# A change to a kernel

A Trainium2 kernel in Tile for eight cores. Each change is traced through the code before it is run; then its result is given, and at the end why.

## The inputs

From the reference program:

~~~python
kernel_name = 'mk_macaron_d1_jaxref_r4_f77b80'
~~~

The reference program's inputs, by name, type and shape, before any split over the cores:

~~~text
L0_attn_x: bfloat16 [2, 4096, 256]
L0_attn_Wq: bfloat16 [256, 256]
L0_attn_bq: bfloat16 [256]
L0_attn_Wk: bfloat16 [256, 256]
L0_attn_bk: bfloat16 [256]
L0_attn_Wv: bfloat16 [256, 256]
L0_attn_bv: bfloat16 [256]
L0_attn_Wo: bfloat16 [256, 256]
L0_attn_bo: bfloat16 [256]
L0_ffn_mix_kernel: bfloat16 [3, 256]
L0_ffn_W1: bfloat16 [9, 256, 64]
L0_ffn_b1: bfloat16 [9, 64]
L0_ffn_W2: bfloat16 [9, 64, 256]
L0_ffn_b2: bfloat16 [9, 256]
L0_ffn_Wo1: bfloat16 [256, 64]
L0_ffn_bo1: bfloat16 [64]
L0_ffn_Wo2: bfloat16 [64, 9]
L0_ffn_bo2: bfloat16 [9]
L0_ffn_gamma: bfloat16 [256]
L0_ffn_beta: bfloat16 [256]
~~~

## The kernel

This version passes the check below. Lines that stand in the diff are not repeated here, as marked.

~~~python
import concourse.bass as bass
from concourse import mybir
from concourse.libnrt import PhysicalAddress, get_dma_mask_from_physical, logical_to_physical_core_id
BF = mybir.dt.bfloat16
F32 = mybir.dt.float32
F16 = mybir.dt.float16
I32 = mybir.dt.int32
ACT = mybir.ActivationFunctionType
# ... lines 9 to 15 stand in the diff
    lg = arm.logical
    return logical_to_physical_core_id(lg - lg % 8 + dst_rank, 0, trn_type="TRN2")
def _masks(arm, ranks, n=4):
    taken = 0
    res = []
    for rk in ranks:
        pd = _peer(arm, rk)
        free = get_dma_mask_from_physical(arm.pa.phys, pd) & ~taken
        m = [e for e in range(16) if free >> e & 1][:n]
        assert len(m) == n, (rk, m)
        mask = sum(1 << e for e in m)
        taken |= mask
        res.append((mask, PhysicalAddress.from_phys(pd)))
    return res
# ... lines 30 to 52 stand in the diff
    D = nc.sync
    def ct(shape, dt, name):
        return cst.tile(shape, dt, name=name)
    warm = ct([1, 1], F32, "warm")
    V.memset(warm[:], 0.0)
    S.activation(warm[:], warm[:], ACT.Tanh)
    pid = nc.partition_id()
    b = (pid >> 2).with_bounds(min_val=0, max_val=1)
    r = (pid & 3).with_bounds(min_val=0, max_val=3)
    xsb = ct([128, 8, 256], BF, "xsb")
    xv = x[:, :, :].rearrange("b (j r p) d -> p b j r d", r=4, p=128)
    hx = ct([16, 256], BF, "hx")
    xc = x[:, :, :].rearrange("b (c q) d -> (b c) q d", q=512)
    def load_x(lo, hi):
        D.dma_start(out=xsb[:, lo:hi, :], in_=xv[:, bass.ds(b, 1), lo:hi, bass.ds(r, 1), :])
    kmb = ct([128, 3, 2], BF, "kmb")
    w1 = ct([128, 2, 640], BF, "w1")
    wo2b = ct([65, 9], BF, "wo2b")
    bo1b = ct([64, 1], BF, "bo1b")
    w2 = ct([128, 5, 256], BF, "w2")
    b1b = ct([128, 5], BF, "b1b")
    b2b = ct([9, 256], BF, "b2b")
    gb = ct([128, 2, 256], BF, "gb")
    bob = ct([128, 256], BF, "bob")
    wq = ct([128, 2, 256], BF, "wq")
    wkx = ct([128, 2, 257], BF, "wkx")
    bqb = ct([128, 2], BF, "bqb")
    wv = ct([128, 2, 256], BF, "wv")
    wo = ct([128, 2, 256], BF, "wo")
    bvb = ct([128, 2], BF, "bvb")
    A = nc.scalar
    W1 = ins["L0_ffn_W1"]
    W2 = ins["L0_ffn_W2"]
    B1i = ins["L0_ffn_b1"]
    bc = lambda t: t.rearrange("(o d) -> o d", o=1).broadcast_to([128, 256])
    A.dma_start(out=kmb[:], in_=ins["L0_ffn_mix_kernel"].rearrange("t (h f) -> f t h", h=2))
    load_x(0, 2)
    A.dma_start(out=w1[:, :, 512:576], in_=ins["L0_ffn_Wo1"].rearrange("(h f) m -> f h m", h=2))
    A.dma_start(out=w1[:, :, 576:640], in_=W1[8].rearrange("(h f) m -> f h m", h=2))
    for h in range(2):
        A.dma_start(out=w1[:, h, 0:512].rearrange("f (p m) -> f p m", p=8), in_=W1[0:8, h * 128:(h + 1) * 128, :].rearrange("p f m -> f p m"))
    ql = ((r * 128 + 511) & 511).with_bounds(min_val=0, max_val=511)
    qr = ((r * 128 + 128) & 511).with_bounds(min_val=0, max_val=511)
    c0 = b * 8
    cl = (c0 + ((r + 3) >> 2)).with_bounds(min_val=0, max_val=9)
    cr = (c0 + ((r + 1) >> 2)).with_bounds(min_val=0, max_val=9)
    D.dma_start(out=hx[1:8, :], in_=xc[bass.ds(cl, 7), bass.ds(ql, 1), :])
    D.dma_start(out=hx[8:15, :], in_=xc[bass.ds(cr, 7), bass.ds(qr, 1), :])
    D.dma_start(out=hx[0:1, :], in_=xc[bass.ds(c0, 1), bass.ds(ql, 1), :])
    D.dma_start(out=hx[15:16, :], in_=xc[bass.ds(c0 + 7, 1), bass.ds(qr, 1), :])
    D.dma_start(out=bo1b[:], in_=ins["L0_ffn_bo1"].rearrange("(m o) -> m o", o=1))
    D.dma_start(out=wo2b[0:64, :], in_=ins["L0_ffn_Wo2"][:, :])
    D.dma_start(out=wo2b[64:65, :], in_=ins["L0_ffn_bo2"].rearrange("(o p) -> o p", o=1))
    load_x(2, 4)
    D.dma_start(out=w2[:, 0:4, :], in_=W2[0:8].rearrange("(c t) m d -> (t m) c d", t=2))
    D.dma_start(out=w2[64:128, 4, :], in_=W2[8])
    load_x(4, 8)
    D.dma_start(out=b1b[0:64, 0:4], in_=B1i[0:8].rearrange("(c t) m -> t m c", t=2)[0])
    D.dma_start(out=b1b[64:128, 0:4], in_=B1i[0:8].rearrange("(c t) m -> t m c", t=2)[1])
    D.dma_start(out=b1b[64:128, 4:5], in_=B1i[8:9].rearrange("p m -> m p"))
    D.dma_start(out=b2b[:], in_=ins["L0_ffn_b2"][:, :])
    D.dma_start(out=gb[:, 0, :], in_=bc(ins["L0_ffn_gamma"]))
    D.dma_start(out=gb[:, 1, :], in_=bc(ins["L0_ffn_beta"]))
    D.dma_start(out=wv[:], in_=ins["L0_attn_Wv"].rearrange("(h k) e -> k h e", h=2))
    D.dma_start(out=wo[:], in_=ins["L0_attn_Wo"].rearrange("(h k) e -> k h e", h=2))
    D.dma_start(out=wq[:], in_=ins["L0_attn_Wq"].rearrange("(h k) e -> k h e", h=2))
    D.dma_start(out=wkx[:, :, 0:256], in_=ins["L0_attn_Wk"].rearrange("(h k) e -> k h e", h=2))
    D.dma_start(out=wkx[:, :, 256:257], in_=ins["L0_attn_bk"].rearrange("(h k o) -> k h o", h=2, o=1))
    D.dma_start(out=bqb[:], in_=ins["L0_attn_bq"].rearrange("(h k) -> k h", h=2))
    D.dma_start(out=bvb[:], in_=ins["L0_attn_bv"].rearrange("(h k) -> k h", h=2))
    D.dma_start(out=bob[:], in_=bc(ins["L0_attn_bo"]))
    onb = ct([128, 128], BF, "onb")
    V.memset(onb[:], 1.0)
    idb = ct([128, 128], BF, "idb")
    idh = ct([128, 128], F16, "idh")
    G.affine_select(out=idb[:], in_=onb[:], pattern=[[-1, 128]], compare_op=OP.is_equal, fill=0.0, base=0, channel_multiplier=1)
    V.tensor_copy(idh[:], idb[:])
    mhalf = ct([128, 8], F32, "mhalf")
    V.memset(mhalf[:], -0.5)
    vt = ct([16, 4], F32, "vt")
    V.memset(vt[:], 1.0)
    G.affine_select(out=vt[:], in_=vt[:], pattern=[[100, 4]], compare_op=OP.not_equal, fill=0.0, base=0, channel_multiplier=1)
    G.affine_select(out=vt[:], in_=vt[:], pattern=[[100, 4]], compare_op=OP.not_equal, fill=0.0, base=-315, channel_multiplier=1)
    valid = ct([16, 1], F32, "valid")
    V.tensor_copy(valid[:], vt[:, bass.ds(r, 1)])
    ramp = ct([128, 9], F32, "ramp")
    for p in range(9):
        V.memset(ramp[:, p:p + 1], 9.0 - p)
    kmf = ct([128, 6], F32, "kmf")
    V.tensor_copy(kmf[:], kmb[:].rearrange("f t h -> f (t h)"))
# ... lines 143 to 154 stand in the diff
    bh = ct([128, 256], F32, "bh")
    xT = ct([128, 2, 8, 130], F16, "xT")
    xT2 = ct([128, 2, 8, 130], F16, "xT2")
    hL = ct([128, 9, 2], F16, "hL")
# ... lines 159 to 165 stand in the diff
    rall = ct([128, 8, 8], F32, "rall")
# ... lines 167 to 185 stand in the diff
        for kt in range(4):
            G.tensor_copy(msk[:, kt, :], stair[:, bass.ds((r + (3 - kt)) * 128, 128)])
    def pt(shape, dt=F32, name="w"):
        return psw.tile(shape, dt, name=name, tag="w")
    def ln_stats(srcs, parts, name, plus=0.0):
        n = len(srcs)
        mv = wk.tile([128, n, 2], F32, name=name + "mv", tag="mv", bufs=16)
        for i, s in enumerate(srcs):
            st = wk.tile([128, 6], F32, name=name + "st", tag="st", bufs=16)
            V.bn_stats(st[:parts], s)
            V.bn_aggr(mv[:parts, i, :], st[:parts])
        rs = wk.tile([128, n], F32, name=name + "rs", tag="rs", bufs=16)
        V.tensor_scalar(rs[:parts], mv[:parts, :, 1], EPS, None, op0=OP.add)
        G.tensor_tensor(rs[:parts], rs[:parts], mhalf[:parts, :n], op=OP.pow)
        if plus is None:
            return rs, mv
        nb = wk.tile([128, n], F32, name=name + "nb", tag="nb", bufs=16)
        V.scalar_tensor_tensor(nb[:parts], mv[:parts, :, 0], -1.0, rs[:parts], op0=OP.mult, op1=OP.mult)
        if plus:
            V.tensor_scalar(nb[:parts], nb[:parts], plus, None, op0=OP.add)
        return rs, nb
    def halo1():
        rs, nb = ln_stats([hx[:]], 16, "h")
        xlh = wk.tile([16, 256], F16, name="xlh", tag="xlh")
        V.tensor_scalar(nb[:16], nb[:16], valid[:], None, op0=OP.mult)
        V.tensor_scalar(rs[:16], rs[:16], valid[:], None, op0=OP.mult)
        G.tensor_scalar(xlh[:], hx[:], rs[:16, 0:1], nb[:16, 0:1], op0=OP.mult, op1=OP.add)
        ph = pt([128, 2, 16], F16, "ph")
        for h in range(2):
            T.transpose(ph[:, h, :], xlh[:, h * 128:(h + 1) * 128], idh[:16, :16])
# ... lines 216 to 301 stand in the diff
    cst_row = ct([128, 256], F32, "crow")
    def fold0():
        bsm = ct([9, 256], F32, "bsm")
        B1 = ct([128, 45], BF, "B1")
        V.memset(B1[:], 0.0)
        V.tensor_copy(B1[0:64, 0:44:11], b1b[0:64, 0:4])
        V.tensor_copy(B1[64:128, 1:45:11], b1b[64:128, 0:4])
        V.tensor_copy(B1[64:128, 44:45], b1b[64:128, 4:5])
        pb = pt([9, 256], F32, "pb")
        for c in range(5):
# ... lines 312 to 320 stand in the diff
            for d in range(2):
                T.transpose(pw[:, v, d, :], wo[:, d, v * 128:(v + 1) * 128], idb[:])
        woT = ct([128, 2, 256], BF, "woT")
        S.copy(woT[:], pw[:].rearrange("p v d c -> p v (d c)"))
        pv = pt([128, 2, 256], F32, "pv")
        for e in range(2):
# ... lines 327 to 333 stand in the diff
        for v in range(2):
            T.matmul(pr[:], lhsT=bvb[:, v:v + 1].broadcast_to([128, 128]), rhs=woT[:, v, :], start=v == 0, stop=False)
# ... lines 336 to 342 stand in the diff
            for k in range(2):
                T.matmul(pa[:], lhsT=wq[:, k, e * 128:(e + 1) * 128], rhs=wkx[:, k, :], start=k == 0, stop=k == 1)
            V.tensor_reduce(sA[:, e:e + 1], pa[:, 0:256], axis=AX.X, op=OP.add)
# ... lines 346 to 352 stand in the diff
        V.memset(onf[:], 1.0)
        V.tensor_reduce(rk[:], wkx[:, :, 0:256], axis=AX.X, op=OP.add)
        V.tensor_tensor(rk[:], wkx[:, :, 256], rk[:], op=OP.subtract)
        V.tensor_tensor(gk[:], rk[:], bqb[:], op=OP.mult)
        pq = pt([128, 8], F32, "pq")
        for k in range(2):
            T.matmul(pq[:, 0:1], lhsT=onf[:], rhs=gk[:, k:k + 1], start=k == 0, stop=k == 1)
        for d in range(2):
            for k in range(2):
                T.matmul(pq[:, 1 + d:2 + d], lhsT=wkx[:, k, d * 128:(d + 1) * 128], rhs=bqb[:, k:k + 1], start=k == 0, stop=k == 1)
            for k in range(2):
                T.matmul(pq[:, 3 + d:4 + d], lhsT=Aw[:, k, d * 128:(d + 1) * 128], rhs=onb[:, 0:1], start=k == 0, stop=k == 1)
        g0 = ct([128, 1], F32, "g0")
        V.tensor_scalar(g0[:], pq[:, 0:1], 1.0 / 256, None, op0=OP.mult)
# ... lines 367 to 523 stand in the diff
        V.tensor_scalar(ok[:], rall[:].rearrange("p r j -> p (r j)"), 1e-30, None, op0=OP.is_gt)
        V.tensor_reduce(okm[:], ok[:], axis=AX.X, op=OP.min)
        pf = pt([1, 1], F32, "pf")
        T.matmul(pf[:], lhsT=okm[:], rhs=onb[:, 0:1], start=True, stop=True)
        fl = ct([1, 1], I32, "fl")
        V.tensor_copy(fl[:], pf[:])
# ... lines 530 to 545 stand in the diff
                nb = (b * 4 + ((r + off) & 3)).with_bounds(min_val=0, max_val=7)
# ... lines 547 to 558 stand in the diff
    p = pt([128, 4, 128], BF, "pmq")
    for kt in range(4):
        T.transpose(p[:, kt, :], msk[:, kt, :], idb[:])
    V.tensor_copy(mq[:], p[:])
    def scores(j, u):
# ... lines 564 to 570 stand in the diff
            V.tensor_tensor(a[:], a[:], mq[:].rearrange("p k q -> p (k q)"), op=OP.mult)
        return a
    for j in range(8):
        nm = wk.tile([128, 9], F32, name="nm", tag="nm")
        for u in range(j + 1):
            a = scores(j, u)
            V.tensor_reduce(nm[:, u:u + 1], a[:], axis=AX.X, op=OP.max)
        V.tensor_reduce(nm[:, 8:9], nm[:, 0:j + 1], axis=AX.X, op=OP.max)
        V.tensor_scalar(nm[:, 8:9], nm[:, 8:9], -1.0, None, op0=OP.mult)
        O = pso.tile([128, 257], F32, name="O", tag="O")
        for u in range(j + 1):
            a = scores(j, u)
            P = ppool.tile([128, 512], BF, name="P", tag="P")
            S.activation(P[:], a[:], ACT.Exp, bias=nm[:, 8:9])
            if u == j:
                V.tensor_tensor(P[:], P[:], mq[:].rearrange("p k q -> p (k q)"), op=OP.mult)
            pp = pt([128, 4, 128], BF, "pp")
            for n in range(4):
                T.transpose(pp[:, n, :], P[:, n * 128:(n + 1) * 128], idb[:])
            PT = ppool.tile([128, 4, 128], BF, name="PT", tag="PT", bufs=2)
            V.tensor_copy(PT[:], pp[:])
            for n in range(4):
                T.matmul(O[:], lhsT=PT[:, n, :], rhs=vslice(4 * u + n), start=u == 0 and n == 0, stop=u == j and n == 3)
        rl = wk.tile([128, 1], F32, name="rl", tag="rl")
        V.reciprocal(rl[:], O[:, 256:257])
        V.scalar_tensor_tensor(x2[:, j, :], O[:, 0:256], rl[:], x1[:, j, :], op0=OP.mult, op1=OP.add)
~~~

## The check

Each version is built for the chip and then run in the instruction-level simulator with its race detector on. The run must end, and the outputs must be finite and agree with the reference within bounds. A version can fail by a data race, a semaphore race, a deadlock, NaN or inf, wrong values, a read of memory that it has not written, or a refusal by the build. The simulator fills memory that was never written with NaN and refuses most reads of bytes that still belong to an earlier tile. Tile gives a tile its slot at its first write; tiles of one tag take their slots in the order in which the code first writes them, while other ready work may be reordered; a deadlock over slots is found when the kernel is built.

## Change 1, to the kernel above

~~~diff
--- before.py
+++ after.py
@@ -9,7 +9,7 @@
 OP = mybir.AluOpType
 AX = mybir.AxisListType
 EPS = 1e-5
-LCOL = 512 + 2 * 257
+LCOL = 256 + 257
 def input_shard_spec():
     return {}
 def _peer(arm, dst_rank):
@@ -30,23 +30,26 @@
 def kernel(tc, ins, outs):
     nc = tc.nc
     with tc.sbuf_pool(name="cst", bufs=1) as cst, \
-            tc.sbuf_pool(name="wk", bufs=3) as wk, \
+            tc.sbuf_pool(name="wk", bufs=4) as wk, \
             tc.sbuf_pool(name="pp", bufs=4) as ppool, \
             tc.psum_pool(name="ps", bufs=4) as psw, \
-            tc.psum_pool(name="po", bufs=2) as pso:
+            tc.psum_pool(name="po", bufs=1) as pso:
         _body(tc, nc, ins, outs[0], cst, wk, ppool, psw, pso)
 def _merge(items):
     import heapq
     q = []
-    for n, (start, pace, gen) in enumerate(items):
-        heapq.heappush(q, (start, n, pace, gen))
+    for n, (start, gen) in enumerate(items):
+        heapq.heappush(q, (start, n, gen))
     while q:
-        t, n, pace, gen = heapq.heappop(q)
+        t, n, gen = heapq.heappop(q)
         try:
-            next(gen)
+            d = next(gen)
         except StopIteration:
             continue
-        heapq.heappush(q, (t + pace, n, pace, gen))
+        heapq.heappush(q, (t + (1.0 if d is None else d), n, gen))
+def _drain(gen):
+    for _ in gen:
+        pass
 def _body(tc, nc, ins, out, cst, wk, ppool, psw, pso):
     x = ins["L0_attn_x"]
     V, S, G, T = nc.vector, nc.scalar, nc.gpsimd, nc.tensor
@@ -143,12 +146,12 @@
     dg = ct([128, 6, 128], BF, "dg")
     for i in range(6):
         V.tensor_scalar(dg[:, i, :], idb[:], kmf[:, i:i + 1], None, op0=OP.mult)
-    t32 = [ct([128, 256], F32, f"t32{i}") for i in range(2)]
-    hkb = [ct([128, 2, 640], BF, f"hkb{i}") for i in range(2)]
-    for i in range(2):
+    t32 = [ct([128, 128], F32, f"t32{i}") for i in range(4)]
+    hkb = [ct([128, 640], BF, f"hkb{i}") for i in range(4)]
+    for i in range(4):
         V.memset(t32[i][64:128, :], 0.0)
         V.memset(t32[i][64:65, :], 1.0)
-        V.memset(hkb[i][:, :, 512:576], 0.0)
+        V.memset(hkb[i][:, 512:576], 0.0)
     wo2 = ct([128, 9], F32, "wo2")
     bo1 = ct([64, 1], F32, "bo1")
     gh = ct([128, 256], BF, "gh")
@@ -159,7 +162,7 @@
     hR = ct([128, 9, 2], F16, "hR")
     V.memset(hL[:], 0.0)
     V.memset(hR[:], 0.0)
-    edge = [ct([128, 2, 2, 2], F16, f"edge{g}") for g in range(4)]
+    edge = [ct([128, 2, 2], F16, f"edge{g}") for g in range(8)]
     x1 = ct([128, 8, 256], F32, "x1")
     x2 = ct([128, 8, 256], F32, "x2")
     rla = ct([128, 8], F32, "rla")
@@ -167,19 +170,24 @@
     stair = ct([128, 896], BF, "stair")
     msk = ct([128, 4, 128], BF, "msk")
     eall = ct([128, 8, 32], F16, "eall")
-    mine = [ct([128, LCOL], BF, f"mine{i}") for i in range(4)]
-    every = [ct([128, 4, LCOL], BF, f"every{i}") for i in range(4)]
-    qT = [ct([128, 2, 256], BF, f"qT{i}") for i in range(4)]
-    osb = [ct([128, 2, 256], BF, f"osb{i}") for i in range(4)]
-    orx = [ct([128, 8, 512], BF, f"orx{i}") for i in range(4)]
-    orx2 = [nc.dram_tensor(f"orx2_{i}", [128, 8, 512], BF) for i in range(4)]
+    mine = [ct([128, LCOL], BF, f"mine{i}") for i in range(8)]
+    every = [ct([128, 4, LCOL], BF, f"every{i}") for i in range(8)]
+    qT = [ct([128, 2, 128], BF, f"qT{i}") for i in range(8)]
+    osb = [ct([128, 256], BF, f"osb{i}") for i in range(8)]
+    orx = [ct([128, 8, 256], BF, f"orx{i}") for i in range(8)]
+    orx2 = [nc.dram_tensor(f"orx2_{i}", [128, 8, 256], BF) for i in range(8)]
+    crowR = ct([128, 256], BF, "crowR")
     def consts2():
         V.memset(w2[0:64, 4, :], 0.0)
-        for g in range(4):
-            V.memset(mine[g][:, 512:].rearrange("p (s c) -> p s c", s=2)[:, :, 256:257], 1.0)
+        V.memset(crowR[:], 0.0)
+        for g in range(8):
+            V.memset(mine[g][:, 512:513], 1.0)
         V.memset(wo2[:], 0.0)
+    def consts2b():
         V.tensor_copy(wo2[0:65, :], wo2b[:])
         V.tensor_copy(bo1[:], bo1b[:])
+        V.tensor_scalar(bh[:], gb[:, 1, :], 0.5, None, op0=OP.mult)
+        V.tensor_scalar(gh[:], gb[:, 0, :], 0.5, None, op0=OP.mult)
     def consts3():
         V.memset(stair[:], 1.0)
         G.affine_select(out=stair[:], in_=stair[:], pattern=[[1, 896]], compare_op=OP.is_ge, fill=0.0, base=-384, channel_multiplier=-1)
@@ -216,86 +224,72 @@
         V.tensor_copy(xT[:, :, :, 0], ph[:, :, 0:8])
         V.tensor_copy(xT[:, :, :, 129], ph[:, :, 8:16])
     xlns = {}
-    def ffn_a(g, src, xTt, which):
-        rs, nb = ln_stats([src(2 * g + i) for i in range(2)], 128, f"a{which}")
-        xln = wk.tile([128, 2, 256], F16, name="xln", tag=f"xln{min(which, 2)}", bufs=4)
-        for i in range(2):
-            G.tensor_scalar(xln[:, i, :], src(2 * g + i), rs[:, i:i + 1], nb[:, i:i + 1], op0=OP.mult, op1=OP.add)
-        xlns[which, g] = xln
-        yield
-        p = pt([128, 2, 2, 128], F16, "ptr")
+    def ffn_a(j, src, which):
+        rs, nb = ln_stats([src], 128, f"a{which}")
+        yield 0.9
+        xln = wk.tile([128, 256], F16, name="xln", tag=f"xln{min(which, 2)}", bufs=8)
+        G.tensor_scalar(xln[:], src, rs[:, 0:1], nb[:, 0:1], op0=OP.mult, op1=OP.add)
+        xlns[which, j] = xln
+    def ffn_t(j, xTt, which):
+        xln = xlns[which, j]
+        p = pt([128, 2, 128], F16, "ptr")
         for h in range(2):
-            for i in range(2):
-                T.transpose(p[:, h, i, :], xln[:, i, h * 128:(h + 1) * 128], idh[:])
-        S.copy(xTt[:, :, 2 * g:2 * g + 2, 1:129], p[:])
+            T.transpose(p[:, h, :], xln[:, h * 128:(h + 1) * 128], idh[:])
+        S.copy(xTt[:, :, j, 1:129], p[:])
         if which >= 2:
-            V.tensor_copy(edge[g][:].rearrange("p e s h -> p h s e"), p[:, :, :, 0:128:127])
-    def ffn_b(g, xTt, which, fin):
-        par = g % 2
-        xln = xlns[which, g]
-        pm = pt([128, 2, 256], F32, "pm")
+            V.tensor_copy(edge[j][:].rearrange("p e h -> p h e"), p[:, :, 0:128:127])
+    def ffn_b(j, xTt, which, src, dst):
+        par = j % 4
+        xln = xlns[which, j]
+        pm = pt([128, 2, 128], F32, "pm")
         for h in range(2):
             for t in range(3):
-                T.matmul(pm[:, h, :], lhsT=dg[:, t * 2 + h, :], rhs=xTt[:, h, 2 * g:2 * g + 2, t:t + 128], start=t == 0, stop=t == 2)
-        xm = wk.tile([128, 2, 256], F16, name="xm", tag="xm")
+                T.matmul(pm[:, h, :], lhsT=dg[:, t * 2 + h, :], rhs=xTt[:, h, j, t:t + 128], start=t == 0, stop=t == 2)
+        xm = wk.tile([128, 2, 128], F16, name="xm", tag="xm")
         S.copy(xm[:], pm[:])
-        yield
+        yield 1.2
         p4 = pt([128, 512], F32, "p4")
         for h in range(2):
-            T.matmul(p4[:, 0:256], lhsT=w1[:, h, 512:640], rhs=xm[:, h, :], start=h == 0, stop=h == 1)
-        S.activation(t32[par][0:64, :], p4[0:64, 0:256], ACT.Tanh, bias=bo1[:])
-        p8 = p4[:, 288:416].rearrange("p (i c) -> p i c", i=2)
-        hs = []
-        for i in range(2):
-            hp = pt([128, 512], F32, "hp")
-            hs.append(hp)
-            for h in range(2):
-                T.matmul(hp[:], lhsT=xm[:, h, i * 128:(i + 1) * 128], rhs=w1[:, h, 0:512], start=h == 0, stop=h == 1)
-        for i in range(2):
-            for h in range(2):
-                T.matmul(p8[:, i, :], lhsT=xm[:, h, i * 128:(i + 1) * 128], rhs=w1[:, h, 576:640], start=h == 0, stop=h == 1)
-        for i in range(2):
-            T.matmul(p4[:, 256 + 16 * i:265 + 16 * i], lhsT=t32[par][:, i * 128:(i + 1) * 128], rhs=wo2[:], start=True, stop=True)
-        sc = p4[:, 256:288].rearrange("p (i c) -> p i c", i=2)[:, :, 0:9]
-        yield
-        mx = wk.tile([128, 2], F32, name="mx", tag="mx", bufs=6)
-        eq = wk.tile([128, 2, 9], F32, name="eq", tag="eq", bufs=6)
-        V.tensor_reduce(mx[:], sc, axis=AX.X, op=OP.max)
-        for i in range(2):
-            V.scalar_tensor_tensor(eq[:, i, :], sc[:, i, :], mx[:, i:i + 1], ramp[:], op0=OP.is_equal, op1=OP.mult)
-        mx2 = wk.tile([128, 2], F32, name="mx2", tag="mx2", bufs=6)
-        V.tensor_reduce(mx2[:], eq[:], axis=AX.X, op=OP.max)
+            T.matmul(p4[:, 0:128], lhsT=w1[:, h, 512:640], rhs=xm[:, h, :], start=h == 0, stop=h == 1)
+        S.activation(t32[par][0:64, :], p4[0:64, 0:128], ACT.Tanh, bias=bo1[:])
+        yield 0.9
+        xb = wk.tile([128, 256], F32, name="xb", tag="xb")
+        G.tensor_tensor(xb[:], src, bh[:], op=OP.add)
+        sc = p4[:, 128:137]
+        T.matmul(sc, lhsT=t32[par][:], rhs=wo2[:], start=True, stop=True)
+        p8 = p4[:, 144:208]
+        for h in range(2):
+            T.matmul(p8, lhsT=xm[:, h, :], rhs=w1[:, h, 576:640], start=h == 0, stop=h == 1)
+        hp = psw.tile([128, 512], F32, name="hp", tag="s", bufs=3)
+        for h in range(2):
+            T.matmul(hp[:], lhsT=xm[:, h, :], rhs=w1[:, h, 0:512], start=h == 0, stop=h == 1)
+        mx = wk.tile([128, 2], F32, name="mx", tag="mx")
+        eq = wk.tile([128, 9], F32, name="eq", tag="eq")
+        V.tensor_reduce(mx[:, 0:1], sc, axis=AX.X, op=OP.max)
+        V.scalar_tensor_tensor(eq[:], sc, mx[:, 0:1], ramp[:], op0=OP.is_equal, op1=OP.mult)
+        V.tensor_reduce(mx[:, 1:2], eq[:], axis=AX.X, op=OP.max)
         hk = hkb[par]
-        V.tensor_tensor(hk[:, :, 512:521], eq[:], mx2[:].unsqueeze(2).broadcast_to([128, 2, 9]), op=OP.is_equal)
-        V.tensor_tensor(hk[:, :, 576:640], p8, hk[:, :, 520:521].broadcast_to([128, 2, 64]), op=OP.mult)
-        for i in range(2):
-            V.tensor_tensor(hk[:, i, 0:512].rearrange("p (c m) -> p c m", c=8), hs[i][:].rearrange("p (c m) -> p c m", c=8),
-                            hk[:, i, 512:520].unsqueeze(2).broadcast_to([128, 8, 64]), op=OP.mult)
-        yield
-        hm = wk.tile([128, 2, 5, 128], BF, name="hm", tag="hm", bufs=2)
-        for i in range(2):
-            pk = pt([128, 5, 128], BF, "pk")
-            for c in range(5):
-                T.transpose(pk[:, c, :], hk[:, i, c * 128:(c + 1) * 128], idb[:])
-            S.copy(hm[:, i], pk[:])
-        yield
-        pc = pt([128, 2, 256], F32, "pc")
-        for i in range(2):
-            T.matmul(pc[:, i, :], lhsT=idh[:], rhs=xln[:, i, :], start=True, stop=False)
-            for c in range(5):
-                T.matmul(pc[:, i, :], lhsT=hm[:, i, c, :], rhs=w2[:, c, :], start=False, stop=c == 4)
-        rs, mv = ln_stats([pc[:, i, :] for i in range(2)], 128, f"b{which}", None)
-        t2 = wk.tile([128, 2, 256], F32, name="t2", tag="t2")
-        for i in range(2):
-            V.scalar_tensor_tensor(t2[:, i, :], pc[:, i, :], mv[:, i, 0:1], gh[:], op0=OP.subtract, op1=OP.mult)
-        yield
-        for i in range(2):
-            xb = wk.tile([128, 256], F32, name="xb", tag="xb")
-            src, dst = fin(2 * g + i)
-            G.tensor_tensor(xb[:], src, bh[:], op=OP.add)
-            V.scalar_tensor_tensor(dst, t2[:, i, :], rs[:, i:i + 1], xb[:], op0=OP.mult, op1=OP.add)
-    fin1 = lambda j: (xsb[:, j, :], x1[:, j, :])
-    fin2 = lambda j: (x2[:, j, :], osb[j // 2][:, j % 2, :])
+        V.tensor_scalar(hk[:, 512:521], eq[:], mx[:, 1:2], None, op0=OP.is_equal)
+        yield 1.0
+        V.tensor_tensor(hk[:, 0:512].rearrange("p (c m) -> p c m", c=8), hp[:].rearrange("p (c m) -> p c m", c=8),
+                        hk[:, 512:520].unsqueeze(2).broadcast_to([128, 8, 64]), op=OP.mult)
+        V.tensor_tensor(hk[:, 576:640], p8, hk[:, 520:521].broadcast_to([128, 64]), op=OP.mult)
+        yield 1.0
+        hm = wk.tile([128, 5, 128], BF, name="hm", tag="hm")
+        pk = pt([128, 5, 128], BF, "pk")
+        for c in range(5):
+            T.transpose(pk[:, c, :], hk[:, c * 128:(c + 1) * 128], idb[:])
+        S.copy(hm[:], pk[:])
+        yield 1.2
+        pc = pt([128, 256], F32, "pc")
+        T.matmul(pc[:], lhsT=idh[:], rhs=xln[:], start=True, stop=False)
+        for c in range(5):
+            T.matmul(pc[:], lhsT=hm[:, c, :], rhs=w2[:, c, :], start=False, stop=c == 4)
+        rs, mv = ln_stats([pc[:]], 128, f"b{which}", None)
+        t2 = wk.tile([128, 256], F32, name="t2", tag="t2")
+        V.scalar_tensor_tensor(t2[:], pc[:], mv[:, 0, 0:1], gh[:], op0=OP.subtract, op1=OP.mult)
+        yield 2.2
+        V.scalar_tensor_tensor(dst, t2[:], rs[:, 0:1], xb[:], op0=OP.mult, op1=OP.add)
     Aw = ct([128, 2, 256], BF, "Aw")
     wvo = ct([128, 2, 256], BF, "wvo")
     cq = ct([128, 2], F32, "cq")
@@ -312,9 +306,7 @@
             T.matmul(pb[:], lhsT=B1[:, c * 9:(c + 1) * 9], rhs=w2[:, c, :], start=c == 0, stop=c == 4)
         V.tensor_copy(bsm[:], b2b[:])
         V.tensor_tensor(w2[0:9, 4, :], pb[:], bsm[:], op=OP.add)
-        yield
-        V.tensor_scalar(gh[:], gb[:, 0, :], 0.5, None, op0=OP.mult)
-        V.tensor_scalar(bh[:], gb[:, 1, :], 0.5, None, op0=OP.mult)
+        yield 0.0
     def fold():
         pw = pt([128, 2, 2, 128], BF, "pw")
         for v in range(2):
@@ -327,7 +319,7 @@
             for v in range(2):
                 T.matmul(pv[:, e, :], lhsT=wv[:, v, e * 128:(e + 1) * 128], rhs=woT[:, v, :], start=v == 0, stop=v == 1)
         S.copy(wvo[:], pv[:])
-        yield
+        yield 1.0
         nob = ct([128, 128], BF, "nob")
         V.memset(nob[:], -1.0)
         pr = pt([128, 256], F32, "pr")
@@ -336,7 +328,11 @@
         for e in range(2):
             T.matmul(pr[:], lhsT=nob[:], rhs=wvo[:, e, :], start=False, stop=e == 1)
         V.tensor_tensor(cst_row[:], pr[:], bob[:], op=OP.add)
-        yield
+        hi = ct([128, 256], BF, "hi")
+        V.tensor_copy(hi[:], cst_row[:])
+        V.tensor_copy(crowR[0:1, :], hi[0:1, :])
+        V.tensor_tensor(crowR[32:33, :], cst_row[32:33, :], hi[32:33, :], op=OP.subtract)
+        yield 1.0
         sA = ct([128, 2], F32, "sA")
         for e in range(2):
             pa = pt([128, 257], F32, "pa")
@@ -346,7 +342,7 @@
             V.tensor_tensor(sA[:, e:e + 1], pa[:, 256:257], sA[:, e:e + 1], op=OP.subtract)
             V.tensor_scalar(sA[:, e:e + 1], sA[:, e:e + 1], 1.0 / 256, None, op0=OP.mult)
             V.tensor_scalar(Aw[:, e, :], pa[:, 0:256], sA[:, e:e + 1], 1.0 / 16, op0=OP.add, op1=OP.mult)
-        yield
+        yield 1.0
         rk = ct([128, 2], F32, "rk")
         gk = ct([128, 2], F32, "gk")
         onf = ct([128, 128], F32, "onf")
@@ -367,157 +363,147 @@
         V.tensor_scalar(cq[:], pq[:, 1:3], g0[:], 1.0 / 16, op0=OP.add, op1=OP.mult)
         V.tensor_tensor(cq[:], cq[:], pq[:, 3:5], op=OP.subtract)
     def kslice(kt, h):
-        sl, rr = kt // 4, kt % 4
-        o = h * 256 + (sl % 2) * 128
-        return every[sl // 2][:, rr, o:o + 128]
+        return every[kt // 4][:, kt % 4, h * 128:(h + 1) * 128]
     def vslice(kt):
-        sl, rr = kt // 4, kt % 4
-        o = 512 + (sl % 2) * 257
-        return every[sl // 2][:, rr, o:o + 257]
+        return every[kt // 4][:, kt % 4, 256:513]
     ov = out[:, :, :].rearrange("b (j r p) d -> b p r j d", r=4, p=128)
     with tc.collective(replica_groups=[list(range(8))],
-                       shared_outs=[hL[:], hR[:], rall[:], eall[:]] + [e[:] for e in every] + [o[:] for o in orx + orx2], sems=18) as cc:
-        kvsem, edsem, osem = cc.sems[0:4], cc.sems[4:8], cc.sems[8:12]
-        fsem, e2sem, o2sem = cc.sems[12], cc.sems[13], cc.sems[14:18]
-        def proj(g):
-            rs, nb = ln_stats([x1[:, 2 * g + i, :] for i in range(2)], 128, "p", 1.0)
-            y = wk.tile([128, 2, 256], BF, name="y", tag="y")
-            for i in range(2):
-                G.tensor_scalar(y[:, i, :], x1[:, 2 * g + i, :], rs[:, i:i + 1], nb[:, i:i + 1], op0=OP.mult, op1=OP.add)
-            yield
-            p = pt([128, 2, 2, 128], BF, "pty")
+                       shared_outs=[hL[:], hR[:], rall[:], eall[:]] + [e[:] for e in every] + [o[:] for o in orx + orx2], sems=27) as cc:
+        kvsem, edsem, osem = cc.sems[0:8], cc.sems[8:16], cc.sems[16:24]
+        fsem, e2sem, o2sem = cc.sems[24], cc.sems[25], cc.sems[26]
+        def proj(j):
+            rs, nb = ln_stats([x1[:, j, :]], 128, "p", 1.0)
+            y = wk.tile([128, 256], BF, name="y", tag="y")
+            S.activation(y[:], x1[:, j, :], ACT.Identity, bias=nb[:, 0:1], scale=rs[:, 0:1])
+            yield 2.0
+            p = pt([128, 2, 128], BF, "pty")
             for h in range(2):
-                for i in range(2):
-                    T.transpose(p[:, h, i, :], y[:, i, h * 128:(h + 1) * 128], idb[:])
-            m = mine[g]
-            yT = m[:, 0:512].rearrange("p (h t) -> p h t", h=2)
-            S.copy(m[:, 0:512], p[:].rearrange("p h i t -> p (h i t)"))
-            yield
-            pv = pt([128, 2, 256], F32, "pvv")
-            for i in range(2):
+                T.transpose(p[:, h, :], y[:, h * 128:(h + 1) * 128], idb[:])
+            m = mine[j]
+            yT = m[:, 0:256].rearrange("p (h t) -> p h t", h=2)
+            S.copy(m[:, 0:256], p[:].rearrange("p h t -> p (h t)"))
+            yield 0.7
+            pv = pt([128, 256], F32, "pvv")
+            T.matmul(pv[:], lhsT=onb[:], rhs=crowR[:], start=True, stop=False)
+            for e in range(2):
+                T.matmul(pv[:], lhsT=yT[:, e, :], rhs=wvo[:, e, :], start=False, stop=e == 1)
+            S.copy(m[:, 256:512], pv[:])
+            yield 0.3
+            pq = pt([128, 2, 128], F32, "pqq")
+            for d in range(2):
                 for e in range(2):
-                    T.matmul(pv[:, i, :], lhsT=yT[:, e, i * 128:(i + 1) * 128], rhs=wvo[:, e, :], start=e == 0, stop=e == 1)
-            S.copy(m[:, 512:].rearrange("p (s c) -> p s c", s=2)[:, :, 0:256], pv[:])
+                    T.matmul(pq[:, d, :], lhsT=Aw[:, e, d * 128:(d + 1) * 128], rhs=yT[:, e, :], start=e == 0, stop=e == 1)
+                S.activation(qT[j][:, d, :], pq[:, d, :], ACT.Identity, bias=cq[:, d:d + 1])
+            yield 0.6
             for arm in tc.SwitchCoreId([mybir.EngineType.Pool], n=128):
                 rank = arm.logical % 8
                 base = rank - rank % 4
                 tr = []
                 for mask, pa in _masks(arm, [base + i for i in range(4)]):
-                    tr.append(bass.RemoteDMATransfer(dma_engine_mask=mask, srcs=[m[:]], dsts=[bass.Dst(every[g][:, rank % 4, :], rid=pa.rid, pnc=pa.pnc, write_sem=kvsem[g].sem)], alu_op=bass.HOSTGEN_ALU_COPY))
+                    tr.append(bass.RemoteDMATransfer(dma_engine_mask=mask, srcs=[m[:]], dsts=[bass.Dst(every[j][:, rank % 4, :], rid=pa.rid, pnc=pa.pnc, write_sem=kvsem[j].sem)], alu_op=bass.HOSTGEN_ALU_COPY))
                 cc.remote_dma_fused(tr)
-            yield
-            pq = pt([128, 2, 256], F32, "pqq")
-            for d in range(2):
-                for e in range(2):
-                    T.matmul(pq[:, d, :], lhsT=Aw[:, e, d * 128:(d + 1) * 128], rhs=yT[:, e, :], start=e == 0, stop=e == 1)
-                S.activation(qT[g][:, d, :], pq[:, d, :], ACT.Identity, bias=cq[:, d:d + 1])
-            for i in range(2):
-                G.tensor_tensor(x1[:, 2 * g + i, :], x1[:, 2 * g + i, :], cst_row[:], op=OP.add)
-        def attn(g):
-            cc.wait_inc(kvsem[g], 16, acquire=[every[g][:]], expected_ns=5000)
-            O = [pso.tile([128, 257], F32, name="O", tag="O") for _ in range(2)]
-            nk = [8 * g + 4, 8 * g + 8]
-            units = [(list(range(2 * i, 2 * i + 2)), True) for i in range(4 * g + 2)] + [(list(range(8 * g + 4, 8 * g + 8)), False)]
-            def soft(n_u, kts, both):
-                w = 256 if both else 128
-                s = psw.tile([128, 512], F32, name="s", tag="s", bufs=2)
-                for n, kt in enumerate(kts):
+        n_soft = [0]
+        def attn(j, pace):
+            cc.wait_inc(kvsem[j], 16, acquire=[every[j][:]], expected_ns=4000)
+            O = pso.tile([128, 257], F32, name="O", tag="O")
+            def soft(u):
+                s = psw.tile([128, 512], F32, name="s", tag="s", bufs=3)
+                for n in range(4):
                     for h in range(2):
-                        T.matmul(s[:, n * w:(n + 1) * w], lhsT=kslice(kt, h), rhs=qT[g][:, h, 256 - w:256], start=h == 0, stop=h == 1)
+                        T.matmul(s[:, n * 128:(n + 1) * 128], lhsT=kslice(4 * u + n, h), rhs=qT[j][:, h, :], start=h == 0, stop=h == 1)
                 a = ppool.tile([128, 512], F32, name="a", tag="a")
-                if n_u % 4 == 3:
+                n_soft[0] += 1
+                if n_soft[0] % 4 == 3:
                     S.activation(a[:], s[:], ACT.Abs)
                 else:
                     V.tensor_scalar(a[:].bitcast(I32), s[:].bitcast(I32), 0x7FFFFFFF, None, op0=OP.bitwise_and)
                 P = ppool.tile([128, 512], BF, name="P", tag="P")
                 S.activation(P[:], a[:], ACT.Exp)
-                if not both:
-                    G.tensor_tensor(P[:], P[:], msk[:].rearrange("p k q -> p (k q)"), op=OP.mult)
-                elif kts[0] >= 8 * g:
-                    m0 = kts[0] - 8 * g
-                    pv = P[:].rearrange("p (k w) -> p k w", k=2)[:, :, 0:128]
-                    G.tensor_tensor(pv, pv, msk[:, m0:m0 + 2, :], op=OP.mult)
+                if u == j:
+                    V.tensor_tensor(P[:], P[:], msk[:].rearrange("p k q -> p (k q)"), op=OP.mult)
                 return P
-            def av(kts, both, P):
-                w = 256 if both else 128
-                for n, kt in enumerate(kts):
-                    for i in ([0, 1] if both else [1]):
-                        o = n * w + (i * 128 if both else 0)
-                        T.matmul(O[i][:], lhsT=P[:, o:o + 128], rhs=vslice(kt), start=kt == 0, stop=kt == nk[i] - 1)
+            def av(u, P):
+                for n in range(4):
+                    T.matmul(O[:], lhsT=P[:, n * 128:(n + 1) * 128], rhs=vslice(4 * u + n), start=u == 0 and n == 0, stop=u == j and n == 3)
+            order = [j] + list(range(j)) if False else list(range(j + 1))
             pend = []
-            for n_u, (kts, both) in enumerate(units):
-                pend.append((kts, both, soft(n_u, kts, both)))
+            for u in order:
+                pend.append((u, soft(u)))
                 if len(pend) > 2:
                     av(*pend.pop(0))
-                yield
+                yield pace
             while pend:
                 av(*pend.pop(0))
-                yield
-            for i in range(2):
-                j = 2 * g + i
-                V.reciprocal(rla[:, j:j + 1], O[i][:, 256:257])
-                V.scalar_tensor_tensor(x2[:, j, :], O[i][:, 0:256], rla[:, j:j + 1], x1[:, j, :], op0=OP.mult, op1=OP.add)
-            yield
-            yield from ffn_a(g, lambda j: x2[:, j, :], xT2, 2)
+                yield pace * 0.6
+            V.reciprocal(rla[:, j:j + 1], O[:, 256:257])
+            V.scalar_tensor_tensor(x2[:, j, :], O[:, 0:256], rla[:, j:j + 1], x1[:, j, :], op0=OP.mult, op1=OP.add)
+            yield 0.4
+            yield from ffn_a(j, x2[:, j, :], 2)
+            yield 0.8
+            ffn_t(j, xT2, 2)
+            yield 0.8
             for arm in tc.SwitchCoreId([mybir.EngineType.Pool], n=128):
                 rank = arm.logical % 8
                 base, rr = rank - rank % 4, rank % 4
                 (mr, par_), (ml, pal) = _masks(arm, [base + (rr + 1) % 4, base + (rr + 3) % 4])
-                lo = 2 * g + (1 if rr == 3 else 0)
-                ro = 2 * g + (0 if rr == 0 else 1)
+                lo = j + (1 if rr == 3 else 0)
+                ro = j + (0 if rr == 0 else 1)
                 cc.remote_dma_fused([
-                    bass.RemoteDMATransfer(dma_engine_mask=mr, srcs=[edge[g][:, 1]], dsts=[bass.Dst(hL[:, lo:lo + 2, :], rid=par_.rid, pnc=par_.pnc, write_sem=edsem[g].sem)], alu_op=bass.HOSTGEN_ALU_COPY),
-                    bass.RemoteDMATransfer(dma_engine_mask=ml, srcs=[edge[g][:, 0]], dsts=[bass.Dst(hR[:, ro:ro + 2, :], rid=pal.rid, pnc=pal.pnc, write_sem=edsem[g].sem)], alu_op=bass.HOSTGEN_ALU_COPY)])
-        def ffn1(g):
-            yield from ffn_a(g, lambda j: xsb[:, j, :], xT, 1)
-            yield
-            yield from ffn_b(g, xT, 1, fin1)
-            yield
-            yield from proj(g)
-        def store(g, rx):
+                    bass.RemoteDMATransfer(dma_engine_mask=mr, srcs=[edge[j][:, 1]], dsts=[bass.Dst(hL[:, lo, :], rid=par_.rid, pnc=par_.pnc, write_sem=edsem[j].sem)], alu_op=bass.HOSTGEN_ALU_COPY),
+                    bass.RemoteDMATransfer(dma_engine_mask=ml, srcs=[edge[j][:, 0]], dsts=[bass.Dst(hR[:, ro, :], rid=pal.rid, pnc=pal.pnc, write_sem=edsem[j].sem)], alu_op=bass.HOSTGEN_ALU_COPY)])
+        def ffn1a(j):
+            yield from ffn_a(j, xsb[:, j, :], 1)
+        def ffn1(j):
+            ffn_t(j, xT, 1)
+            yield 0.9
+            yield from ffn_b(j, xT, 1, xsb[:, j, :], x1[:, j, :])
+            yield 0.5
+            yield from proj(j)
+        def store(j, rx):
             for bb in range(2):
-                for s in range(2):
-                    D.dma_start(out=ov[bb, :, :, 2 * g + s, :], in_=rx[:, 4 * bb:4 * bb + 4, s * 256:(s + 1) * 256])
+                D.dma_start(out=ov[bb, :, :, j, :], in_=rx[:, 4 * bb:4 * bb + 4, :])
         waited = set()
-        def ffn2(g):
-            for k in (g, g + 1):
-                if k < 4 and k not in waited:
+        def ffn2(j):
+            for k in (j, j + 1):
+                if k < 8 and k not in waited:
                     waited.add(k)
-                    cc.wait_inc(edsem[k], 8, acquire=[hL[:, 2 * k:2 * k + 3], hR[:, 2 * k:2 * k + 3]], expected_ns=3500)
-            V.tensor_copy(xT2[:, :, 2 * g:2 * g + 2, 0], hL[:, 2 * g:2 * g + 2, :].rearrange("p s h -> p h s"))
-            V.tensor_copy(xT2[:, :, 2 * g:2 * g + 2, 129], hR[:, 2 * g + 1:2 * g + 3, :].rearrange("p s h -> p h s"))
-            yield
-            yield from ffn_b(g, xT2, 2, fin2)
-            yield
-            cc.remote_dma_broadcast_einops(orx[g][:], osb[g][:].rearrange("p s d -> p (s d)"), remote_sem=osem[g], repeat="R p f -> S p R f")
-            yield
-            yield
-            cc.wait_inc(osem[g], 16, acquire=[orx[g][:]])
-            store(g, orx[g])
+                    cc.wait_inc(edsem[k], 8, acquire=[hL[:, k:k + 2], hR[:, k:k + 2]], expected_ns=3000)
+            V.tensor_copy(xT2[:, :, j, 0], hL[:, j, :])
+            V.tensor_copy(xT2[:, :, j, 129], hR[:, j + 1, :])
+            yield 0.4
+            yield from ffn_b(j, xT2, 2, x2[:, j, :], osb[j][:])
+            yield 0.6
+            cc.remote_dma_broadcast_einops(orx[j][:], osb[j][:], remote_sem=osem[j], repeat="R p f -> S p R f")
+            yield 3.5
+            cc.wait_inc(osem[j], 16, acquire=[orx[j][:]])
+            store(j, orx[j])
         def early():
+            consts2()
+            yield 1.5
             halo1()
-            yield
-            consts2()
-            yield
+            yield 2.0
+            consts2b()
+            yield 2.0
             yield from fold0()
-            yield
+            yield 1.0
             yield from fold()
-            yield
+            yield 1.0
             consts3()
         def flags():
             cc.remote_dma_broadcast_einops(rall[:], rla[:], remote_sem=fsem, repeat="R p f -> S p R f")
             yield
-        _merge([(0, 1.0, early())] + [(0.1 + 4.6 * g, 1.2, ffn1(g)) for g in range(4)] + [
-            (23.0, 1.1, attn(0)),
-            (29.0, 1.1, attn(1)),
-            (41.0, 1.1, attn(2)),
-            (56.0, 1.1, attn(3)),
-            (62.0, 1.5, ffn2(0)),
-            (74.0, 1.5, ffn2(1)),
-            (90.0, 0.1, flags()),
-            (92.0, 1.2, ffn2(2)),
-            (95.0, 1.2, ffn2(3)),
-        ])
+        T1 = [9.0 + 3.5 * j for j in range(8)]
+        plan = [(5.0, early())]
+        plan += [(5.5 + (0 if j == 0 else 2.5) + 0.6 * j, ffn1a(j)) for j in range(8)]
+        plan += [(T1[j], ffn1(j)) for j in range(8)]
+        A = [26.5, 30.0, 33.5, 37.0, 43.0, 50.5, 59.5, 70.0]
+        P = [1.1, 1.1, 1.1, 1.5, 1.5, 1.5, 1.5, 1.5]
+        plan += [(A[j], attn(j, P[j])) for j in range(8)]
+        F = [43.0, 47.0, 52.0, 57.0, 64.0, 80.0, 88.0, 91.0]
+        plan += [(F[j], ffn2(j)) for j in range(8)]
+        plan += [(88.5, flags())]
+        with tc.manual_schedule(engines={mybir.EngineType.Pool}):
+            _merge(plan)
         cc.wait_inc(fsem, 16, acquire=[rall[:]])
         ok = ct([128, 64], F32, "ok")
         okm = ct([128, 1], BF, "okm")
@@ -530,16 +516,15 @@
         fv = nc.values_load(fl[0:1, 0:1], min_val=0, max_val=128)
         with tc.If(fv < THRESH):
             slow(tc, nc, V, S, G, T, ct, pt, wk, ppool, pso, kslice, vslice, qT, msk, idb, x1, x2)
-            for g in range(4):
-                for _ in ffn_a(g, lambda j: x2[:, j, :], xT2, 3):
-                    pass
+            for j in range(8):
+                _drain(ffn_a(j, x2[:, j, :], 3))
+                ffn_t(j, xT2, 3)
             ed2 = ct([128, 2, 8, 2], F16, "ed2")
             V.tensor_copy(ed2[:, 0].rearrange("p s h -> p h s"), xT2[:, :, :, 1])
             V.tensor_copy(ed2[:, 1].rearrange("p s h -> p h s"), xT2[:, :, :, 128])
             cc.remote_dma_broadcast_einops(eall[:], ed2[:].rearrange("p e s h -> p (e s h)"), remote_sem=e2sem, repeat="R p f -> S p R f")
             cc.wait_inc(e2sem, 16, acquire=[eall[:]])
             ev = eall[:].rearrange("p r (e s h) -> p r e s h", e=2, s=8)
-            pads = []
             for e, off in ((1, 3), (0, 1)):
                 pd = ct([128, 10, 2], F16, f"pad{e}")
                 V.memset(pd[:], 0.0)
@@ -547,12 +532,12 @@
                 V.tensor_copy(pd[:, 1:9, :], ev[:, bass.ds(nb, 1), e, :, :].rearrange("p r s h -> p (r s) h"))
                 st = ((r + 3) >> 2).with_bounds(min_val=0, max_val=1) if e else (1 + ((r + 1) >> 2)).with_bounds(min_val=1, max_val=2)
                 V.tensor_copy(xT2[:, :, :, 0 if e else 129], pd[:, bass.ds(st, 8), :].rearrange("p s h -> p h s"))
-            for g in range(4):
-                for _ in ffn_b(g, xT2, 3, fin2):
-                    pass
-                cc.remote_dma_broadcast_einops(orx2[g][:], osb[g][:].rearrange("p s d -> p (s d)"), remote_sem=o2sem[g], repeat="R p f -> S p R f")
-                cc.wait_inc(o2sem[g], 16, acquire=[orx2[g][:]])
-                store(g, orx2[g])
+            for j in range(8):
+                _drain(ffn_b(j, xT2, 3, x2[:, j, :], osb[j][:]))
+                cc.remote_dma_broadcast_einops(orx2[j][:], osb[j][:], remote_sem=o2sem, repeat="R p f -> S p R f")
+            cc.wait_inc(o2sem, 128, acquire=[o[:] for o in orx2])
+            for j in range(8):
+                store(j, orx2[j])
 THRESH = 128
 def slow(tc, nc, V, S, G, T, ct, pt, wk, ppool, pso, kslice, vslice, qT, msk, idb, x1, x2):
     mq = ct([128, 4, 128], BF, "mq")
@@ -564,7 +549,7 @@
         s = pt([128, 512], F32, "s")
         for n in range(4):
             for h in range(2):
-                T.matmul(s[:, n * 128:(n + 1) * 128], lhsT=qT[j // 2][:, h, (j % 2) * 128:(j % 2 + 1) * 128], rhs=kslice(4 * u + n, h), start=h == 0, stop=h == 1)
+                T.matmul(s[:, n * 128:(n + 1) * 128], lhsT=qT[j][:, h, :], rhs=kslice(4 * u + n, h), start=h == 0, stop=h == 1)
         a = ppool.tile([128, 512], F32, name="a", tag="a")
         V.tensor_scalar(a[:].bitcast(I32), s[:].bitcast(I32), 0x7FFFFFFF, None, op0=OP.bitwise_and)
         if u == j:
~~~

### Trace

1. The hunks in the diff's order.
   - `LCOL` goes from 1026 to 513.
   - Pools: `wk` bufs 3 to 4, `po` bufs 2 to 1. `_merge` takes its step from each yield, and `_drain` is added.
   - `t32` and `hkb` become four single-tile buffers. `edge`, `mine`, `every`, `qT`, `osb`, `orx` and `orx2` become eight. `crowR` is new.
   - `consts2` is split into `consts2` and `consts2b`, and `gh`/`bh` move out of `fold0`.
   - `ffn_a`, `ffn_t` and `ffn_b` work on one tile. `hp` moves to PSUM tag "s" with bufs=3.
   - `fold` fills `crowR`. `proj` adds it by a matmul, and the addition of `cst_row` to `x1` goes.
   - Semaphores go from 18 to 27. `attn`, `ffn2` and `store` go per tile.
   - A new plan runs under `tc.manual_schedule(engines={mybir.EngineType.Pool})`.
   - The slow path uses one `o2sem` to 128, and `qT[j]`.

2. PSUM banks: tag "w" takes 4, "s" takes 3, "O" takes 1, which is 8 of 8. A tile of [128,512] F32 is one 2 KiB bank, and `pk` is 5·128·2 = 1280 bytes. It fits. In SBUF, `every` is 8·4·513·2 = 32832 bytes per partition, equal to 4·4·1026·2. Other growth is small.

3. Does the new constant row give the same mathematics? `V.memset(crowR[:], 0.0)` runs first. Then row 0 takes `hi` and row 32 takes `cst_row - hi`. `lhsT=onb[:]` is all ones, so each output row of `pv` gets hi plus the remainder, with `start=True`. The two `wvo` matmuls then add with `start=False`. Column 512 of `mine` is 1.0, so dividing by `O[:, 256:257]` leaves the constant intact, and the dropped addition to `x1` is replaced. Both inputs of the subtraction start at partition 32, one quadrant. This closes, for the slow path too, because it reads the same `vslice`.

4. Are the constants written before their readers in plan order? `early` starts at 5.0: `consts2` at 5.0, `halo1` at 6.5, `consts2b` at 8.5, `fold0` at 10.5, `fold` at 11.5 (`crowR` at 12.5, `Aw` at 13.5, `cq` at 14.5), then `consts3`. `ffn1(0)` starts at 9.0. Tanh with `bo1` comes at 11.1, `xb` with `bh` at 12.0, `w2` in `pc` at 15.2, and `proj` at 17.9. Each writer precedes its reader. `hk` columns 521 to 575 keep the zero from `V.memset(hkb[i][:, 512:576], 0.0)`, and `t32` rows 64 to 127 are preset.

5. Can "O" with one slot jam? First `av` against the previous division:
   - attn(0) divides at 28.26, and attn(1) first writes at 32.2.
   - attn(1) divides at 33.52, and attn(2) first writes at 35.7.
   - attn(2) divides at 38.12, and attn(3) writes at 40.0, dividing at 44.8.
   - attn(4) writes at 46.0 and divides at 52.3; attn(5) writes at 53.5 and divides at 61.3.
   - attn(6) writes at 62.5 and divides at 71.8; attn(7) writes at 73.0.
   
   No two overlap in code order.

6. Other slots. `p4` lives 1.9 units in `ffn_b`, and starts are at least 3 apart, so tag "w" always has slots left. `xb` lives 5.4 units with four slots, and at most a few bodies overlap. `xln1` and `xln2` hold eight each. `hp` lives 1.0 in tag "s". Code order overcommits none of these.

7. PSUM sharing within a tile. The score matmul into `p4` has `start=True` and clears the bank's bits, but `p4[:, 0:128]` was complete and is read by the Tanh that feeds it. The later `p8` group starts with its own `start=True`. The Trainium skill says such a clear touches bits, not data, so nothing is lost.

8. Semaphore counts. `kvsem[j]`: four senders with four engines each give 16. `edsem[j]`: two writers of four give 8. `o2sem`: 8 tiles of 16 give 128, waited once for all, so no partial count is taken as a tile. The indices `cc.sems[0:8]`, `[8:16]`, `[16:24]`, 24, 25, 26 make 27.

9. Halo indices. Rank 3 writes edge j into `hL` slot j+1 of rank 0, and rank 0 writes edge j into `hR` slot j of rank 3. `ffn2(j)` reads `hL[:, j]` and `hR[:, j + 1]`, so it needs edge j, on rank 0 also edge j-1 and on rank 3 also edge j+1; `for k in (j, j + 1)` waits for j and j+1, and edge j-1 was waited for by an earlier tile. Slot 8 of rank 0's `hL` lies within 9. The addresses close.

10. Is every send ahead of its wait in plan order? The key/value send of `proj(j)` is at T1[j] + 12.5: 21.5 for tile 0 against a wait at 26.5, 32.0 for tile 3 against 37.0, and 46.0 for tile 7 against 70.0. These close. `flags` at 88.5 follows the last `rla` at 83.8.

11. The same test for edges. The send comes 0.4 + 0.9 + 0.8 + 0.8 = 2.9 after the division.
    - ffn2(0) at 43 needs edge 1, sent at 36.4.
    - ffn2(1) at 47 needs edge 2, sent at 41.0.
    - ffn2(2) at 52 needs edge 3, sent at 47.7.
    - ffn2(3) at 57 needs edge 4, sent at 55.2.
    - ffn2(4) at 64.0 needs edge 5. attn(5) starts at 50.5 with pace 1.5: softs at 50.5, 52.0, 53.5, 55.0, 56.5, 58.0, `av` at 59.5 and 60.4, division at 61.3, `ffn_a` at 61.7 and 62.6, `ffn_t` at 63.4, send at 64.2.
    - ffn2(5) at 80 needs edge 6, sent at 74.7; ffn2(6) at 88 needs edge 7, sent at 86.7.
    
    One pair is inverted: `cc.wait_inc(edsem[5], 8, ...)` is emitted at 64.0, and the `remote_dma_fused` that raises `edsem[5]` elsewhere is emitted at 64.2.

12. Does the inversion matter? Edge 4 is already in `waited` through ffn2(3), so ffn2(4) waits for exactly `edsem[5]`. All eight cores run this same plan, so each neighbour has the same order. The send stands in `tc.SwitchCoreId([mybir.EngineType.Pool], n=128)`, and the new `manual_schedule` names Pool, which reads as holding that engine to code order. If the wait stands on the Pool queue, each core waits for edge 5 from neighbours that stand at the same wait ahead of their own send. The Trainium skill lists an unsatisfiable set of semaphore waits as a cause of a hang. In the code before the change the nearest pair had a wide margin (attn(2) sends at 57.5, ffn2(1) waits at 74).

13. Which engine carries `wait_inc` is not printed. If it sat elsewhere, the vector copies behind it would likely not block the send, because the `edge[5]` copy was emitted at 63.4. The 3.5-unit yield before the `osem` wait and the Pool-only manual order fit a wait that occupies Pool.

14. Weighing. Arithmetic, slots, banks, counts and initialisation close. The one surviving fault is the order of the wait on `edsem[5]` and its send, off by 0.2 plan units and the same on all cores. With Pool held to code order, the forecast is a hang in ffn2(4), certain on every schedule if the wait is on Pool. What remains in favour of a pass is the unprinted engine of the wait.

Verdict before the run: it deadlocks (chance of passing: 36 in 100).

### Result

The version passed the check.

## Why change 1 passed

A near version read memory that it had not written, or went out of bounds:

~~~text
concourse.bass_interp.WorkerFailure: Worker process crashed during simulation: 1 (exit code 1), 2 (exit code 1), 3 (exit code 1), 4 (exit code 1), 5 (exit code 1), 6 (exit code 1), 7 (exit code 1), 8 (exit code 1)
Worker 1 raised RuntimeError: Attempt to read data for sbuf tensor bh_223 (id: 44) accessed memory that's uninitialized
(The other workers' errors are in this exception's `raised`, and on stderr.)
~~~

From that version to this one:

~~~diff
--- before.py
+++ after.py
@@ -187,4 +187,6 @@
         V.tensor_copy(wo2[0:65, :], wo2b[:])
         V.tensor_copy(bo1[:], bo1b[:])
+        V.tensor_scalar(bh[:], gb[:, 1, :], 0.5, None, op0=OP.mult)
+        V.tensor_scalar(gh[:], gb[:, 0, :], 0.5, None, op0=OP.mult)
     def consts3():
         V.memset(stair[:], 1.0)
@@ -251,7 +253,7 @@
             T.matmul(p4[:, 0:128], lhsT=w1[:, h, 512:640], rhs=xm[:, h, :], start=h == 0, stop=h == 1)
         S.activation(t32[par][0:64, :], p4[0:64, 0:128], ACT.Tanh, bias=bo1[:])
+        yield 0.9
         xb = wk.tile([128, 256], F32, name="xb", tag="xb")
         G.tensor_tensor(xb[:], src, bh[:], op=OP.add)
-        yield 0.9
         sc = p4[:, 128:137]
         T.matmul(sc, lhsT=t32[par][:], rhs=wo2[:], start=True, stop=True)
@@ -305,7 +307,5 @@
         V.tensor_copy(bsm[:], b2b[:])
         V.tensor_tensor(w2[0:9, 4, :], pb[:], bsm[:], op=OP.add)
-        yield 1.0
-        V.tensor_scalar(gh[:], gb[:, 0, :], 0.5, None, op0=OP.mult)
-        V.tensor_scalar(bh[:], gb[:, 1, :], 0.5, None, op0=OP.mult)
+        yield 0.0
     def fold():
         pw = pt([128, 2, 2, 128], BF, "pw")
~~~

The decisive place is the first read of `bh`. `_merge` fixes the order in which the code is written, and a read takes its dependency from writes already made.

In this version `consts2b` writes `bh` at 5.0 + 1.5 + 2.0 = 8.5. `ffn1(0)` starts at 9.0, enters `ffn_b` at 9.9, issues the Tanh at 11.1 and, after the moved `yield 0.9`, reads `bh` in `G.tensor_tensor(xb[:], src, bh[:], op=OP.add)` at 12.0. That leaves 3.5 units.

In the near version the write followed `yield 1.0` in `fold0`: 10.5 + 1.0 = 11.5. The read stood before `yield 0.9`, at 11.1. The read was written 0.4 before any write, which is exactly the message's uninitialised read of `bh_223`. Either move alone reverses that pair (8.5 before 11.1, or 11.5 before 12.0; each alone not run). `gh` is first read at 15.2, so it was safe in both.

In the kernel before change 1, `xb` came at the end of `ffn_b`, at 8.5 by the old paces, with `bh` written at 3.0.

The `edsem[5]` order is harmless: by the tools' source `cc.wait_inc` executes nothing by default. Later accesses of the acquired `hL` and `hR` wait for the count. Rule: code and message for `bh`, settled tool fact for the wait.

On a chip. No chip run of this version is shown, and a pass in the simulator leaves that open.

The trace in hindsight. Steps 12 to 14 went wrong. They took `cc.wait_inc(edsem[k], 8, acquire=[hL[:, k:k + 2], hR[:, k:k + 2]], expected_ns=3000)` as an instruction that might hold Pool, and forecast a hang from that. The call passes no `block_collective=True`; it is a declaration, so Pool meets no wait at 64.0.

The inversion of 0.2 in step 11 is counted correctly. The printed neighbours fit this: what waits for `edsem[5]` is the `V.tensor_copy` read of `hR[:, 5]` on Vector (`hL[:, 4]` lies outside the acquired `hL[:, 5:7]`); the `edge[5]` copy that feeds the send is written before it, at 63.4, though only Pool is held to code order; and the first Pool instruction of `ffn2(4)`, its `xb`, comes only at 66.5, after the send at 64.2. The inversion is still present in the passing version. Step 13 saw the copy at 63.4, then argued for Pool from the length of a yield, which shows nothing. Step 12 also misnamed the nearest old pair: attn(3) sent at 76.9 against ffn2(2) at 92, a margin of 15.1, where attn(2) and ffn2(1) had 16.5.

Step 4 did visit the decisive place, with the right times 8.5 and 12.0, and closed it correctly.

To carry over. When a merged schedule moves a constant's write or its first read across a yield, add up the yields on both sides and check that the write is traced first. Before calling a wait and send order a hang, establish which later instructions really hold for the count.
